# A change to a kernel

A Trainium2 kernel in raw Bass. Each change is traced through the code before it is run; then its result is given, and at the end why.

## The inputs

From the reference program:

~~~python
kernel_name = 'mk_gnn_resnorm_d1_gnn_r8_331a59'
~~~

The reference program's inputs, by name, type and shape:

~~~text
x: float32 [1250, 512]
src: int32 [40000]
dst: int32 [40000]
node_vec1: float32 [1250, 1]
L0_gnn_f_w1: float32 [64, 16]
L0_gnn_f_b1: float32 [16]
L0_gnn_f_w2: float32 [16, 16]
L0_gnn_f_b2: float32 [16]
L0_gnn_s1_w: float32 [4, 16, 512]
L0_gnn_s1_b: float32 [4, 512]
L0_gnn_b1_w: float32 [4, 16, 512]
L0_gnn_b1_b: float32 [4, 512]
L0_gnn_wq: float32 [4, 512, 512]
L0_gnn_bq: float32 [4, 512]
L0_gnn_wk: float32 [4, 512, 512]
L0_gnn_bk: float32 [4, 512]
L0_gnn_wv: float32 [4, 512, 512]
L0_gnn_bv: float32 [4, 512]
L0_gnn_wo: float32 [4, 512, 512]
L0_gnn_bo: float32 [4, 512]
L0_gnn_s2_w: float32 [4, 16, 512]
L0_gnn_s2_b: float32 [4, 512]
L0_gnn_b2_w: float32 [4, 16, 512]
L0_gnn_b2_b: float32 [4, 512]
L0_gnn_m_w1: float32 [4, 512, 512]
L0_gnn_m_b1: float32 [4, 512]
L0_gnn_m_w2: float32 [4, 512, 512]
L0_gnn_m_b2: float32 [4, 512]
~~~

## The kernel

This version passes the check below. Parts that the changes do not touch are left out, as marked.

~~~python
from contextlib import ExitStack
import concourse.bass as bass
from concourse import mybir
F32 = mybir.dt.float32
F32R = mybir.dt.float32r
F16 = mybir.dt.float16
BF16 = mybir.dt.bfloat16
I32 = mybir.dt.int32
ALU = mybir.AluOpType
ACT = mybir.ActivationFunctionType
AX_X = mybir.AxisListType.X
NODES = 1250
DIM = 512
EDGES = 40000
BLOCKS = 4
HEADS = 4
FREQS = 32
CONDS = 16
EPS = 1e-5
TILE = 125
TILES = NODES // TILE
PAIR = 2 * TILE
GROUPS = NODES // PAIR
KC = DIM // 128
HALF = 125
PARTS = 4
STEPS = EDGES // (PARTS * HALF)
MATS = 6
NEXT = 4
CUT = 7
STACK = 96
BANK = 512
COLS = [(0, 512), (512, 1024), (1024, NODES)]
QSCALE = float(DIM // HEADS) ** -0.5
BIG = 1e30
TWO_PI = 6.283185307179586
PI_HI = 6.28125
PI_MID = 0.0019350051879882812
PI_LO = TWO_PI - PI_HI - PI_MID
# ... lines 40 to 45 stand in the diff
def split_products(h, l, h2, l2):
    return [(h, h2), (h, l2), (l, h2)]
def gnn_kernel(nc, x, src, dst, node_vec, weights, stacks, bias_cols, f_w1, f_b1, f_w2, f_b2, consts, iota_row, out):
    ctx = ExitStack()
    with ctx:
        top = [1152]
        def size_of(shape, dt):
            size = 2 if dt in (F16, BF16) else 4
            for n in shape[1:]:
                size *= n
            return (size + 31) // 32 * 32
        def at(name, shape, dt, offset=None):
            if offset is None:
                offset, top[0] = top[0], top[0] + size_of(shape, dt)
            return nc.alloc_sbuf_tensor_at(name, shape, dt, offset=offset)
        def sem(name):
            return ctx.enter_context(nc.semaphore(name))
        x_sb = at("x_sb", [TILE, TILES, DIM], F32)
        cond_stack = at("cond_stack", [STACK, NODES], F32R)
        ident = at("ident", [128, 128], F32)
        bcol = at("bcol", [128, 3, BLOCKS, KC], F32)
        bq_scaled = at("bq_scaled", [128, BLOCKS, KC], F32)
        cond_group = at("cond_group", [STACK, PAIR], F32R)
        ones_stack = at("ones_stack", [64, TILE], F32R)
        stats = at("stats", [TILE, 2, 6], F32)
        mean_var = at("mean_var", [TILE, 2, 2], F32)
        var_eps = at("var_eps", [TILE, 2], F32)
        rstd = at("rstd", [TILE, 2], F32)
        minus_half = at("minus_half", [TILE, TILES], F32)
        row_max = at("row_max", [TILE, 8], F32)
        neg_max = at("neg_max", [TILE, 8], F32)
        den = at("den", [TILE, 8], F32)
        den_safe = at("den_safe", [TILE, 8], F32)
        rden = at("rden", [TILE, 8], F32)
        diag = at("diag", [TILE, 2, TILE], F32)
# ... lines 81 to 105 left out
        f_stats = at("f_stats", [TILE, TILES, 6], F32, vh_at + 14048)
        f_mean_var = at("f_mean_var", [TILE, TILES, 2], F32, vh_at + 14304)
        f_var = at("f_var", [TILE, TILES], F32, vh_at + 14400)
        f_rstd = at("f_rstd", [TILE, TILES], F32, vh_at + 14464)
        wh_at = top[0]
        w_hi = at("w_hi", [128, NEXT, KC, DIM], F32R)
        x0_sb = at("x0_sb", [TILE, TILES, DIM], F32, wh_at)
        wl_at = top[0]
        w_lo = at("w_lo", [128, NEXT, KC, DIM], F32R)
        pt = [at(f"pt{i}", [TILE, 2, 2, PAIR], F32R, wh_at + offset) for i, offset in enumerate((0, 4000, 13216, 17216))]
# ... lines 116 to 157 left out
        nv = setup("nv", [TILE, TILES], F32)
        phase = setup("phase", [TILE, TILES, FREQS], F32)
        turns = setup("turns", [TILE, TILES, FREQS], F32)
        emb = setup("emb", [TILE, TILES, 2 * FREQS], F32)
        emb_t = setup("emb_t", [2 * FREQS, NODES], F32)
        gate_z = setup("gate_z", [CONDS, NODES], F32)
        small = setup("small", [128, 2], F32)
        w1_sb = setup("w1_sb", [2 * FREQS, CONDS], F32)
        w2_sb = setup("w2_sb", [CONDS, STACK], F32)
        cond_f = setup("cond_f", [STACK, NODES], F32)
        gate_e = setup("gate_e", [CONDS, NODES], F32)
        gate_r = setup("gate_r", [CONDS, NODES], F32)
        stack_raw = at("stack_raw", [STACK, BLOCKS, DIM], F32, y_at)
        stack_r = at("stack_r", [STACK, BLOCKS, DIM], F32R, y_at + 8192)
        ps = ctx.enter_context(nc.psum_tensor("ps", [128, 8 * BANK], F32))
        T_BANK, O_BANK = 5, 7
        def bank(n, parts=128, cols=BANK, start=0):
            return ps[0:parts, n * BANK + start:n * BANK + start + cols]
        def tiles_of(n):
            return bank(n, 128, KC * TILE).rearrange("p (c n) -> p c n", c=KC)
        def chunks(start):
            cuts = [0] + [b * BANK - start for b in range(1, 9) if 0 < b * BANK - start < NODES] + [NODES]
            return list(zip(cuts, cuts[1:]))
        lnc_dram = nc.dram_tensor("lnc_dram", [TILES, TILE, NODES], F32, kind="Internal").ap()
        stk_dram = nc.dram_tensor("stk_dram", [CUT, BLOCKS + 1, STACK, DIM], F32, kind="Internal").ap()
        win_dram = nc.dram_tensor("win_dram", [TILES, 2], F32, kind="Internal").ap()
        by_pe = "mod_ps yt_ps h_ps s_ps pv_done wo_ps bc_ps m2_ps v_ps".split()
        by_dve = "y_done yl_done vl_done kl_done ttr_done xb_done ptl_done of_done xc_done hl_done rden_done".split()
        by_act = "hraw_done ct_copied noedge_ready".split()
        by_pool = "ol_done lnc_ready".split()
        s = {name: sem(name) for name in by_pe + by_dve + by_act + by_pool + (
            "consts_in nv_in edges_in w1_in x_in stack_in stack_hi stack_split stack_out "
            "phase_done reduced emb_ready emb_ps emb_t_ready z_ps z_ready e_ready e1_ready r_ready "
            "s_ready c_ps c_ready cond_ready bq_ready edge_float edge_ps edge_t_ready step_stat step_wide_ready bound_ps "
            "win_step win_out win_row_in scan_step win_ready const_ready zero_ready "
            "ct_ps cn_ps ln_ready lnc_out "
            "w_hi_done w_lo_done m_hi0_done m_hi1_done m_lo0_done m_lo1_done stk_a_in stk_b_in stk_c_in stk_d_in "
            "cg_ready stat_done mv_done vareps_done rstd_done z_done yh_done "
# ... lines 196 to 202 stand in the diff
        lnc_in = [sem(f"lnc{i}_in") for i in range(2)]
        block = ctx.enter_context(nc.Block())
        freqs = cst[0:TILE, 130:130 + FREQS]
        arange_p = cst[0:TILES, 164:164 + STEPS]
        win_lo, win_hi = cst[0:TILES, 128:129], cst[0:TILES, 129:130]
        idn = cst[:, 384:512]
        def tile_of(buffer, t):
            return buffer[:, bass.ds(t, 1), :].rearrange("p a d -> p (a d)")
        def tile_of_dram(buffer, t):
            return buffer[bass.ds(t, 1)].rearrange("a p d -> (a p) d")
        def wait_apart(engine, semaphore, value):
            engine.wait_ge(semaphore, value)
            engine.sem_inc(s["apart"], 1)
        def start_counts(engine, semaphores):
            for semaphore in semaphores:
                engine.sem_inc(semaphore, START)
        @block.sync
        def _(sp):
            sp.sem_inc(s["lnc_out"], 16)
            sp.sem_inc(s["stack_out"], 16)
            sp.dma_start(cst[:], consts).then_inc(s["consts_in"], 16)
            sp.dma_start(edge_int[:, 0], src.rearrange("(p j) -> p j", p=STEPS)).then_inc(s["edges_in"], 16)
            sp.dma_start(edge_int[:, 1], dst.rearrange("(p j) -> p j", p=STEPS)).then_inc(s["edges_in"], 16)
            sp.dma_start(nv[:], node_vec).then_inc(s["nv_in"], 16)
            sp.dma_start(iota[:], iota_row).then_inc(s["consts_in"], 16)
            sp.dma_start(w1_sb[:], f_w1).then_inc(s["w1_in"], 16)
            sp.dma_start(w2_sb[:], f_w2).then_inc(s["w1_in"], 16)
            sp.dma_start(small[0:CONDS, 0:1], f_b1).then_inc(s["w1_in"], 16)
            sp.dma_start(small[0:STACK, 1:2], f_b2).then_inc(s["w1_in"], 16)
            sp.dma_start(bcol[:].rearrange("p a b c -> p (a b c)"), bias_cols).then_inc(s["w1_in"], 16)
            sp.wait_ge(s["win_step"], 7)
            sp.dma_start(win_dram, win[:, 4:6]).then_inc(s["win_out"], 16)
            sp.wait_ge(s["win_out"], 16)
            sp.dma_start(win_row[:].rearrange("o t c -> o (t c)"),
                         win_dram.rearrange("t c -> (t c)").rearrange("(o n) -> o n", o=1)).then_inc(s["win_row_in"], 16)
# ... lines 238 to 241 left out
            sp.dma_start(x_sb[:], x.rearrange("(t p) d -> p t d", p=TILE)).then_inc(s["x_in"], 16)
# ... lines 243 to 246 left out
            with sp.Fori(0, CUT) as t:
# ... lines 248 to 252 left out
                sp.dma_start(stk_dram[bass.ds(t, 1), 0:BLOCKS].rearrange("a b r d -> (a r) b d"),
                             stack_r[:].bitcast(F32)).then_inc(s["stack_out"], 16)
                sp.dma_start(stk_dram[bass.ds(t, 1), BLOCKS].rearrange("a r d -> (a r) d"),
# ... lines 256 to 262 left out
            with sp.Fori(0, BLOCKS) as blk:
# ... lines 264 to 290 left out
            sp.wait_ge(s["w_lo_done"], NEXT * (BLOCKS + 1))
            sp.dma_start(x0_sb[:], x.rearrange("(t p) d -> p t d", p=TILE)).then_inc(s["x0_in"], 16)
            for t in range(TILES):
                sp.wait_ge(s["f_out"], t + 1)
                sp.dma_start(out[t * TILE:(t + 1) * TILE, :], x_sb[:, t, :]).then_inc(s["stored"], 16)
            sp.wait_ge(s["stored"], 16 * TILES)
        @block.tensor
        def _(pe):
# ... lines 299 to 301 left out
            for e in range(2):
                for part in range(PARTS):
                    mm = pe.transpose(bank(3 + e, HALF, STEPS, STEPS * part), edge_f[:, e, HALF * part:HALF * part + HALF],
# ... lines 305 to 311 left out
            for t in range(TILES):
                mm = pe.transpose(bank(t // 4, 2 * FREQS, TILE, TILE * (t % 4)), emb[:, t, :], idn[0:TILE, 0:TILE])
# ... lines 314 to 328 left out
            def window(t, first=False, read=False):
# ... lines 330 to 338 left out
                with pe.Fori(0, length) as k:
                    for part in range(PARTS):
                        pe.wait_ge(onehot_ready[part], base + k + 1)
                        for a, b in chunks(0):
                            mm = pe.matmul(ps[0:TILE, a:b], onehot_dst[:, part, :], onehot_src[:, part, a:b],
                                           start=False, stop=False)
                        mm.then_inc(onehot_used[part], 1)
# ... lines 346 to 379 left out
            def features(out_bank, col, wh, wl, y, f):
                steps = [(a[:, c, 128 * f:128 * f + 128], b[:, c, :]) for a, b in split_products(wh, wl, *y) for c in range(KC)]
                for i, (a, b) in enumerate(steps):
                    mm = pe.matmul(bank(out_bank, 128, PAIR, col), a, b, start=i == 0, stop=i == len(steps) - 1)
                return mm
            def rows(out_bank, h, l, j, wh, wl, bias):
                pe.matmul(bank(out_bank, TILE), ones_stack[:], bias, start=True, stop=False)
                steps = [(a[:, c, TILE * j:TILE * j + TILE], b[:, c, :]) for a, b in split_products(h, l, wh, wl) for c in range(KC)]
                for i, (a, b) in enumerate(steps):
# ... lines 389 to 393 left out
            with pe.Fori(0, BLOCKS) as blk:
                it0 = blk * GROUPS
# ... lines 396 to 408 left out
                def project_even(g, y):
# ... lines 410 to 415 left out
                    pe.wait_ge(s["xc_done"], START + 2 * it0)
# ... lines 417 to 434 left out
                pe.wait_ge(s["hraw_done"], START + 2 * it0)
# ... lines 436 to 440 left out
                def scores(it, h, j, i):
# ... lines 442 to 446 left out
                    for part, (a, b) in enumerate(split_products(q_hi, q_lo, k_hi, k_lo)):
                        mm = pe.matmul(ps[0:TILE, NODES * j + lo:NODES * j + hi], a[:, h, TILE * j:TILE * j + TILE],
                                       b[:, h, lo:hi], start=part == 0, stop=part == 2)
# ... lines 450 to 461 left out
                def weigh(it, h, dp):
# ... lines 463 to 468 left out
                    for i, (a, b) in enumerate(steps):
# ... lines 470 to 482 left out
                def attend(g, first, last):
                    it = blk * GROUPS + g
                    for h in range(HEADS):
# ... lines 486 to 495 left out
                        if h == 1 and not first:
                            pe.wait_ge(s["xb_done"], START + 2 * it)
# ... lines 498 to 520 left out
                        if h == 0 and not first:
                            pe.wait_ge(s["xb_done"], START + 2 * it - 1)
# ... lines 523 to 531 left out
                it = it0 + GROUPS - 1
# ... lines 533 to 539 left out
                pe.wait_ge(s["ql_done"], HEADS * it0 + 1)
                for i in range(3):
                    scores(it0, 0, 0, i)
                for i in range(3):
                    scores(it0, 0, 1, i)
# ... lines 545 to 553 left out
                for j in range(2):
                    output(it0 + GROUPS - 1, 6 + j, j)
# ... lines 556 to 565 left out
                def contract(g, h_hi=h_hi, h_lo=h_lo):
                    it = blk * GROUPS + g
                    pe.wait_ge(s["hh_done"], it + 1)
                    pe.wait_ge(s["hl_done"], START + it + 1)
                    for j in range(2):
                        pe.wait_ge(s["xc_done"], START + 2 * it + j - 1)
                        mm = rows(6 + j, h_hi, h_lo, j, m_hi[:, 1], m_lo[:, 1], stk_c[2][0:64, :])
                        mm.then_inc(s["m2_ps"], 1)
                def mlp(g, first, last):
                    n = GROUPS * (2 * blk + 1) + g + 1
                    if last:
                        pe.wait_ge(s["stk_a_in"], 16 * (blk + 2))
                        modulate(n, stk_a[:, 0, :], stk_a[:, 1, :])
                    else:
                        modulate(n, stk_c[0][:], stk_c[1][:])
                    hidden(g)
                    turn_rows(n)
                    if not first:
                        contract(g - 1)
                mlp(0, True, False)
                pe.wait_ge(s["xb_done"], START + 2 * GROUPS * (blk + 1))
                pe.wait_ge(s["m_hi1_done"], blk + 1)
                pe.wait_ge(s["m_lo1_done"], blk + 1)
                wait_apart(pe, s["stk_d_in"], 16 * (blk + 1))
                with pe.Fori(1, GROUPS - 1) as g:
                    mlp(g, False, False)
                mlp(GROUPS - 1, False, True)
                contract(GROUPS - 1, *h_last)
        @block.vector
        def _(dve):
            start_counts(dve, [s[name] for name in by_dve])
            dve.memset(ones_f[:], 1.0).then_inc(s["const_ready"], 1)
            dve.memset(zero10[:], 0.0).then_inc(s["const_ready"], 1)
            dve.memset(minus_half[:], -0.5).then_inc(s["const_ready"], 1)
            dve.memset(zeros[:], 0.0).then_inc(s["zero_ready"], 1)
            dve.wait_ge(s["edges_in"], 32)
            for e in range(2):
                dve.tensor_copy(edge_f[:, e], edge_int[:, e]).then_inc(s["edge_float"], 1)
            dve.wait_ge(s["edge_float"], 2)
            dve.tensor_reduce(step_stats[:, 0:1], edge_f[:, 1, :], AX_X, ALU.min).then_inc(s["step_stat"], 1)
            dve.tensor_reduce(step_stats[:, 1:2], edge_f[:, 1, :], AX_X, ALU.max).then_inc(s["step_stat"], 1)
            dve.wait_ge(s["step_stat"], 2)
            dve.wait_ge(s["const_ready"], 3)
# ... lines 609 to 635 stand in the diff
            dve.wait_ge(s["bound_ps"], 1)
            least, most = bank(6, TILES, STEPS), bank(6, TILES, STEPS, STEPS)
            then("scan_step", dve.tensor_scalar(win_a[:], least, win_hi, None, ALU.is_le))
            then("win_step", dve.scalar_tensor_tensor(out=win_rel[:], in0=most, scalar=win_lo, in1=win_a[:], op0=ALU.is_ge, op1=ALU.mult))
            then("scan_step", dve.scalar_tensor_tensor(out=win_first[:], in0=win_rel[:], scalar=-1000.0, in1=arange_p, op0=ALU.mult, op1=ALU.add))
            then("scan_step", dve.scalar_tensor_tensor(out=win_last[:], in0=arange_p, scalar=-999.0, in1=win_rel[:], op0=ALU.add, op1=ALU.mult))
            then("win_step", dve.tensor_reduce(win[:, 0:1], win_first[:], AX_X, ALU.min))
            then("win_step", dve.tensor_reduce(win[:, 1:2], win_last[:], AX_X, ALU.max))
            then("win_step", dve.tensor_scalar(win[:, 4:5], win[:, 0:1], float(STEPS - 1), None, ALU.min))
# ... lines 645 to 650 stand in the diff
            dve.tensor_scalar(bq_scaled[:], bcol[:, 0], QSCALE, None, ALU.mult).then_inc(s["bq_ready"], 1)
            dve.wait_ge(s["win_row_in"], 16)
            then("scan_step", dve.tensor_copy(win_scan[:, 2, :], win_row[:, :, 1]))
            then("scan_step", dve.tensor_tensor_scan(win_scan[:, 0, :], ones_f[0:1, 0:TILES], win_scan[:, 2, :], 0.0, ALU.mult, ALU.add))
            then("scan_step", dve.tensor_tensor(win_scan[:, 1, :], win_scan[:, 0, :], win_scan[:, 2, :], ALU.subtract))
            dve.tensor_copy(win_int[:, 0, :], win_row[:, :, 0]).then_inc(s["win_ready"], 1)
            dve.tensor_copy(win_int[:, 1, :], win_row[:, :, 1]).then_inc(s["win_ready"], 1)
            dve.tensor_copy(win_int[:, 2, :], win_scan[:, 1, :]).then_inc(s["win_ready"], 1)
            dve.wait_ge(s["win_ready"], 3)
            dve.wait_ge(s["edge_t_ready"], 2)
            def window(t):
                first = dve.value_load(win_int[0:1, 0, bass.ds(t, 1)], min_val=0, max_val=STEPS - 1)
                length = dve.value_load(win_int[0:1, 1, bass.ds(t, 1)], min_val=1, max_val=STEPS)
                base = dve.value_load(win_int[0:1, 2, bass.ds(t, 1)], min_val=0, max_val=STEPS * TILES)
                with dve.Fori(0, length) as k:
                    step = nc.s_assert_within(first + k, 0, STEPS - 1, skip_runtime_bounds_check_because="a window ends at the last step")
                    for part in range(PARTS):
                        wait_apart(dve, onehot_used[part], START + base + k)
                        dve.tensor_scalar(onehot_dst[:, part, :], iota[:, bass.ds(t * TILE, TILE)],
                                          dst_t[:, part, bass.ds(step, 1)], None, ALU.is_equal)
                        dve.tensor_scalar(onehot_src[:, part, :], iota[:],
                                          src_t[:, part, bass.ds(step, 1)], None, ALU.is_equal).then_inc(onehot_ready[part], 1)
            with dve.Fori(0, GROUPS) as t:
                window(t)
                wait_apart(dve, s["e1_ready"], 1)
                dve.reciprocal(gate_r[:, bass.ds(t * PAIR, PAIR)], gate_e[:, bass.ds(t * PAIR, PAIR)]).then_inc(s["r_ready"], 1)
            def statistics(n, g):
                for j in range(2):
                    dve.bn_stats(stats[:, j, :], tile_of(x_sb, 2 * g + j)).then_inc(s["stat_done"], 1)
# ... lines 680 to 698 stand in the diff
                                  y[0][:, :, TILE * j:TILE * j + TILE].bitcast(F32), ALU.subtract).then_inc(s["yl_done"], 1)
            dve.wait_ge(s["x_in"], 16)
            statistics(0, 0)
            with dve.Fori(GROUPS, TILES) as t:
                window(t)
            dve.wait_ge(s["stack_out"], 16 * (2 * CUT + 1))
            modulated(0, 0)
            for j in range(2):
                low_rows(0, Y[0], j)
            dve.wait_ge(s["lnc_out"], 16 * (TILES + 1))
            statistics(1, 1)
            with dve.Fori(0, BLOCKS) as blk:
                it0 = blk * GROUPS
                def low_keys(g, first_bank=6):
                    for i in range(2):
                        dve.wait_ge(s["kh_done"], 2 * (it0 + g) + i + 1)
                        for f in (2 * i, 2 * i + 1):
                            mm = dve.scalar_tensor_tensor(out=k_lo[:, f, bass.ds(g * PAIR, PAIR)], in0=bank(first_bank + i, 128, PAIR, PAIR * (f % 2)),
                                                          scalar=bcol[:, 1, bass.ds(blk, 1), f], in1=k_hi[:, f, bass.ds(g * PAIR, PAIR)].bitcast(F32),
                                                          op0=ALU.add, op1=ALU.subtract)
                        mm.then_inc(s["kl_done"], 1)
                def low_values(g, v_bank, j):
                    dve.wait_ge(s["vh_done"], 2 * (it0 + g) + j + 1)
                    dve.tensor_tensor(tile_of(v_lo, 2 * g + j), bank(v_bank, TILE), tile_of(v_hi, 2 * g + j).bitcast(F32),
                                      ALU.subtract).then_inc(s["vl_done"], 1)
                def high_queries(g, h):
                    dve.tensor_copy(q_hi[:, h, :], q_raw[:, h, bass.ds(g * PAIR, PAIR)]).then_inc(s["qh_done"], 1)
                def project(g, y, v_bank, last):
                    n = 2 * GROUPS * blk + g + 1
                    modulated(n, g + 1)
                    low_keys(g)
                    for j in range(2):
                        low_rows(n, y, j)
                    if not last:
                        statistics(n + 1, g + 2)
                    for j in range(2):
                        low_values(g, v_bank + j, j)
                wait_apart(dve, s["xc_done"], START + 2 * it0)
# ... lines 737 to 741 left out
                dve.wait_ge(s["q_done"], 2 * it0 + 2)
# ... lines 743 to 745 left out
                def masked_max(it, h, j):
                    n = 2 * h + j
                    if h == 0:
                        dve.wait_ge(lnc_in[j], 16 * (it + 1))
                    wait_apart(dve, s["s_ps"], START + 8 * it + n + 1)
                    dve.tensor_tensor_reduce(probs[n % PSLOTS][:], ps[0:TILE, NODES * j:NODES * j + NODES], lnc_sb[j][:],
                                             1.0, -BIG / 10, ALU.add, ALU.max, row_max[:, n:n + 1]).then_inc(s["ttr_done"], 1)
                    dve.wait_ge(s["ttr_done"], START + 8 * it + n + 1)
                    dve.tensor_scalar(neg_max[:, n:n + 1], row_max[:, n:n + 1], -1.0, None, ALU.mult).then_inc(s["negm_done"], 1)
                def low_probs(it, h, dp):
                    n = 5 * h + dp
                    dve.wait_ge(s["pth_done"], 5 * HEADS * it + n + 1)
                    dve.tensor_tensor(pt[n % TSLOTS][:, 1], bank(T_BANK + n % 2, TILE, 2 * PAIR).rearrange("p (e n) -> p e n", e=2),
                                      pt[n % TSLOTS][:, 0].bitcast(F32), ALU.subtract).then_inc(s["ptl_done"], 1)
                def normalise(it, h):
                    dve.wait_ge(s["bc_done"], HEADS * it + h + 1)
                    dve.wait_ge(s["ol_done"], START + HEADS * it + h)
                    dve.tensor_tensor(o_f[:], bank(O_BANK, 128, PAIR), rbc[:], ALU.mult).then_inc(s["of_done"], 1)
                def add_output(g, out_bank, j):
                    dve.wait_ge(s["wo_ps"], START + 2 * (it0 + g) + j + 1)
                    dve.tensor_tensor(tile_of(x_sb, 2 * g + j), bank(out_bank, TILE), tile_of(x_sb, 2 * g + j),
                                      ALU.add).then_inc(s["xb_done"], 1)
                def attend(g, first, last):
                    it = blk * GROUPS + g
                    for h in range(HEADS):
                        before = (it, h - 1) if h else None if first else (it - 1, HEADS - 1)
                        nxt = (it, h + 1) if h + 1 < HEADS else None if last else (it + 1, 0)
                        if nxt:
                            masked_max(*nxt, 0)
                        low_probs(it, h, 0)
                        dve.wait_ge(s["exp_done"], 8 * it + 2 * h + 2)
                        dve.tensor_scalar(den_safe[:, 2 * h:2 * h + 2], den[:, 2 * h:2 * h + 2], 1e-30, None, ALU.max).then_inc(s["densafe_done"], 1)
                        dve.wait_ge(s["densafe_done"], HEADS * it + h + 1)
                        dve.reciprocal(rden[:, 2 * h:2 * h + 2], den_safe[:, 2 * h:2 * h + 2]).then_inc(s["rden_done"], 1)
                        if before:
                            normalise(*before)
                        low_probs(it, h, 1)
                        low_probs(it, h, 2)
# ... lines 784 to 790 stand in the diff
                        low_probs(it, h, 4)
                        if h == 0 and not first:
                            add_output(g - 1, T_BANK + 1, 1)
                        if not last:
                            high_queries(g + 1, h)
                        elif h == HEADS - 2:
# ... lines 797 to 802 stand in the diff
                for j in range(2):
                    low_values(GROUPS - 1, 5 + j, j)
                attend(0, True, False)
                with dve.Fori(1, GROUPS - 1) as g:
                    attend(g, False, False)
# ... lines 808 to 813 stand in the diff
                dve.tensor_tensor(m_lo[:, 0], stage[0][:], m_hi[:, 0].bitcast(F32), ALU.subtract).then_inc(s["m_lo0_done"], 1)
                for j in range(2):
                    add_output(GROUPS - 1, 6 + j, j)
                dve.wait_ge(s["xb_done"], START + 2 * GROUPS * (blk + 1))
                def residual(g):
                    it = blk * GROUPS + g
                    for j in range(2):
                        dve.wait_ge(s["m2_ps"], START + 2 * it + j + 1)
                        dve.tensor_tensor(tile_of(x_sb, 2 * g + j), bank(6 + j, TILE), tile_of(x_sb, 2 * g + j),
                                          ALU.add).then_inc(s["xc_done"], 1)
                n1 = GROUPS * (2 * blk + 1)
                def split_hidden(g, h_hi=h_hi, h_lo=h_lo):
                    it = blk * GROUPS + g
                    dve.wait_ge(s["hraw_done"], START + 2 * it + 2)
                    dve.tensor_copy(h_hi[:], h_raw[:]).then_inc(s["hh_done"], 1)
                    dve.wait_ge(s["hh_done"], it + 1)
                    dve.tensor_tensor(h_lo[:], h_raw[:], h_hi[:].bitcast(F32), ALU.subtract).then_inc(s["hl_done"], 1)
                def mlp(g):
                    modulated(n1 + g + 1, g + 1)
                    for j in range(2):
                        low_rows(n1 + g + 1, y_c, j)
# ... lines 835 to 841 stand in the diff
                statistics(n1 + 2, 2)
                split_hidden(0)
                with dve.Fori(1, GROUPS - 2) as g:
                    mlp(g)
                modulated(n1 + GROUPS - 1, GROUPS - 1)
                for j in range(2):
                    low_rows(n1 + GROUPS - 1, y_c, j)
                dve.wait_ge(s["xc_done"], START + 2 * it0 + 2)
                statistics(n1 + GROUPS, 0)
                residual(GROUPS - 3)
                split_hidden(GROUPS - 2)
                modulated(n1 + GROUPS, 0)
                for j in range(2):
                    low_rows(n1 + GROUPS, Y[0], j)
                split_hidden(GROUPS - 1, *h_last)
                dve.wait_ge(s["xc_done"], START + 2 * it0 + 4)
                statistics(n1 + GROUPS + 1, 1)
                residual(GROUPS - 2)
# ... lines 860 to 872 stand in the diff
                dve.tensor_scalar(x_sb[:, t, :], x_sb[:, t, :], f_mean_var[:, t, 0:1], f_rstd[:, t:t + 1],
                                  ALU.subtract, ALU.mult).then_inc(s["f_out"], 1)
        @block.scalar
        def _(act):
            start_counts(act, [s[name] for name in by_act])
            for shift in range(2):
                act.wait_ge(s["reduced"], (7, 15)[shift])
                part = emb[:, :, FREQS * shift:FREQS * shift + FREQS]
                act.activation(part, part, ACT.Sin).then_inc(s["emb_ready"], 1)
            act.wait_ge(s["emb_ps"], 1)
            for i, n in enumerate((4, 4, 2)):
                act.activation(emb_t[:, 4 * TILE * i:4 * TILE * i + n * TILE], bank(i, 2 * FREQS, n * TILE),
                               ACT.Copy).then_inc(s["emb_t_ready"], 1)
            act.wait_ge(s["z_ps"], 1)
            act.wait_ge(s["w1_in"], 80)
            act.activation(gate_z[:], ps[0:CONDS, 3 * BANK:3 * BANK + NODES], ACT.Identity, bias=small[0:CONDS, 0:1]).then_inc(s["z_ready"], 1)
            act.wait_ge(s["z_ready"], 1)
            act.activation(gate_e[:], gate_z[:], ACT.Exp, scale=-1.0).then_inc(s["e_ready"], 1)
            def split_hi(turn, stage_n, matrix):
                act.wait_ge(stage_in[stage_n], 16 * (turn + 1))
                act.activation(matrix, stage[stage_n][:], ACT.Copy).then_inc(s["w_hi_done"], 1)
            def copy_counts(t):
                act.wait_ge(s["ct_ps"], t + 1)
                act.activation(ct_sb[:], ps[0:TILE, 0:NODES], ACT.Copy).then_inc(s["ct_copied"], 1)
            def log_counts(t):
                act.wait_ge(s["cn_ps"], t + 1)
                act.wait_ge(s["lnc_ready"], START + t)
                for i, n in enumerate((4, 4, 2)):
                    window = bank(3 + i, TILE, n * TILE).rearrange("p (a b) -> p a b", a=n)
                    mm = act.activation(ln_c[:, 4 * i:4 * i + n, :], window, ACT.Ln, bias=float(2.0 ** -60))
                mm.then_inc(s["ln_ready"], 1)
                for i, n in enumerate((4, 4, 2)):
                    window = bank(3 + i, TILE, n * TILE).rearrange("p (a b) -> p a b", a=n)
                    mm = act.activation(no_edge[:, 4 * i:4 * i + n, :], window, ACT.Relu, bias=BIG, scale=-BIG)
                mm.then_inc(s["noedge_ready"], 1)
# ... lines 908 to 942 left out
            with act.Fori(0, BLOCKS) as blk:
                it0 = blk * GROUPS
                def copy_queries(g, first_bank=4):
                    for i in range(2):
                        wait_apart(act, s["q_ps"], 2 * (it0 + g) + i + 1)
# ... lines 948 to 951 left out
                def high_keys(g, first_bank=6):
                    for i in range(2):
                        wait_apart(act, s["k_ps"], 2 * (it0 + g) + i + 1)
# ... lines 955 to 960 left out
                def rows_and_values(g, y, v_bank):
                    for j in range(2):
                        high_rows(2 * GROUPS * blk + g + 1, y, j)
                    for j in range(2):
                        wait_apart(act, s["v_ps"], START + 2 * (it0 + g) + j + 1)
# ... lines 966 to 1015 left out
                for j in range(2):
                    exponent(it0, 0, j)
                for j in range(2):
                    act.wait_ge(s["v_ps"], START + 2 * (it0 + GROUPS - 1) + j + 1)
# ... lines 1020 to 1024 left out
                n1 = GROUPS * (2 * blk + 1)
                copy_spread(it0 + GROUPS - 1, HEADS - 1)
                high_rows(n1, y_c, 0)
                high_output(it0 + GROUPS - 1, HEADS - 1)
                high_rows(n1, y_c, 1)
                for g in range(GROUPS):
# ... lines 1031 to 1038 left out
                    for j in range(2):
                        high_rows(n1 + g + 1, Y[0] if g == GROUPS - 1 else y_c, j)
# ... lines 1041 to 1043 left out
        def _(pool):
# ... lines 1045 to 1049 left out
            pool.tensor_scalar(gate_e[:], gate_e[:], 1.0, None, ALU.add).then_inc(s["e1_ready"], 1)
# ... lines 1051 to 1066 left out
            pool.tensor_tensor(gate_r[:], gate_r[:], gate_z[:], ALU.mult).then_inc(s["s_ready"], 1)
# ... lines 1068 to 1077 left out
            def deviation(n):
                wait_apart(pool, s["mv_done"], 2 * n + 2)
                pool.tensor_scalar(var_eps[:], mean_var[:, :, 1], EPS, None, ALU.add).then_inc(s["vareps_done"], 1)
# ... lines 1081 to 1088 left out
            with pool.Fori(0, BLOCKS) as blk:
                it0 = blk * GROUPS
                n0 = 2 * GROUPS * blk
                n1 = n0 + GROUPS
# ... lines 1093 to 1095 left out
                deviation(n1 - 1)
                condition(n1, 0)
                def low_queries(g, h):
                    pool.wait_ge(s["qh_done"], HEADS * (it0 + g) + h + 1)
                    pool.tensor_tensor(q_lo[:, h, :], q_raw[:, h, bass.ds(g * PAIR, PAIR)], q_hi[:, h, :].bitcast(F32), ALU.subtract).then_inc(s["ql_done"], 1)
                def low_output(it, h):
                    pool.wait_ge(s["oh_done"], HEADS * it + h + 1)
                    pool.wait_ge(s["wo_ps"], START + 2 * it)
                    pool.tensor_tensor(o_lo[:, h, :], o_f[:], o_hi[:, h, :].bitcast(F32), ALU.subtract).then_inc(s["ol_done"], 1)
                def attend(g, first, last):
                    it = blk * GROUPS + g
                    for h in range(HEADS):
                        before = (it, h - 1) if h else None if first else (it - 1, HEADS - 1)
                        pool.wait_ge(s["bc_ps"], START + HEADS * it + h)
                        wait_apart(pool, s["rden_done"], START + HEADS * it + h + 1)
                        for j in range(2):
                            mm = pool.tensor_scalar(diag[:, j, :], ident[0:TILE, 0:TILE], rden[:, 2 * h + j:2 * h + j + 1], None, ALU.mult)
                        mm.then_inc(s["diag_done"], 1)
                        if h == HEADS - 1 and last:
                            deviation(n1)
                        if before:
                            low_output(*before)
                        if not last:
                            low_queries(g + 1, h)
                for h in range(HEADS):
                    low_queries(0, h)
                attend(0, True, False)
                with pool.Fori(1, GROUPS - 1) as g:
                    attend(g, False, False)
                attend(GROUPS - 1, False, True)
                low_output(it0 + GROUPS - 1, HEADS - 1)
                condition(n1 + 1, 1)
                pool.wait_ge(s["m_hi1_done"], blk + 1)
                pool.tensor_tensor(m_lo[:, 1], stage[1][:], m_hi[:, 1].bitcast(F32), ALU.subtract).then_inc(s["m_lo1_done"], 1)
                for g in range(GROUPS):
                    deviation(n1 + g + 1)
# ... lines 1132 to 1137 stand in the diff
            pool.tensor_tensor(f_rstd[:], f_var[:], minus_half[:], ALU.pow).then_inc(s["f_rstd"], 1)
def kernel(**inputs):
    import numpy as np
    import concourse.bacc as bacc
    from concourse.bass_utils import run_bass_kernel_spmd
    a = {k.replace("L0_gnn_", ""): np.ascontiguousarray(v) for k, v in inputs.items()}
    f32 = np.float32
    def chunked(w):
        return w.reshape(KC, 128, DIM).transpose(1, 0, 2).reshape(128, KC * DIM)
    mats = [chunked(a[name][b]) for b in range(BLOCKS) for name in ("wq", "wk", "wv", "wo", "m_w1", "m_w2")]
    mats += mats[:NEXT]
    stacks = np.zeros((7, BLOCKS, 32, DIM), f32)
    for kind, (w, b) in enumerate((("s1_w", "s1_b"), ("b1_w", "b1_b"), (None, "bv"), (None, "bo"),
                                   ("s2_w", "s2_b"), ("b2_w", "b2_b"), (None, "m_b2"))):
        if w:
            stacks[kind, :, 0:CONDS] = a[w]
        stacks[kind, :, CONDS] = a[b]
    bias_cols = np.stack([a[n].reshape(BLOCKS, KC, 128) for n in ("bq", "bk", "m_b1")]).transpose(3, 0, 1, 2).reshape(128, -1)
    w2 = np.zeros((CONDS, STACK), f32)
    b2 = np.zeros((STACK, 1), f32)
    for i in range(3):
        w2[:, 32 * i:32 * i + CONDS] = a["f_w2"]
        b2[32 * i:32 * i + CONDS, 0] = a["f_b2"]
    b2[CONDS] = b2[32 + CONDS] = 1.0
    consts = np.zeros((128, 512), f32)
    consts[0:TILES, 128] = TILE * np.arange(TILES)
    consts[0:TILES, 129] = TILE * np.arange(TILES) + TILE - 1
    consts[:, 130:130 + FREQS] = np.arange(1, FREQS + 1, dtype=f32) * f32(2.0 * np.pi / 16)
    for kind in (0, 4):
        consts[[CONDS, 32 + CONDS, 64 + CONDS], 260 + kind] = 1.0
    consts[:, 164:164 + STEPS] = 1000.0 + np.arange(STEPS)
    consts[:, 384:512] = np.eye(128)
    arrays = {
        "x": a["x"], "src": a["src"], "dst": a["dst"], "node_vec": np.ascontiguousarray(a["node_vec1"].reshape(TILES, TILE).T),
        "weights": np.ascontiguousarray(np.stack(mats)), "stacks": stacks, "bias_cols": np.ascontiguousarray(bias_cols),
# ... lines 1173 to 1182 left out
~~~

## The check

Each version is built for the chip and then run in the instruction-level simulator with its race detector on. The run must end, and the outputs must be finite and agree with the reference within bounds. A version can fail by a data race, a semaphore race, a deadlock, NaN or inf, wrong values, a read of memory that it has not written, or a refusal by the build. The simulator fills memory that was never written with NaN and refuses most reads of bytes that still belong to an earlier tile.

## Change 1, to the kernel above

~~~diff
--- before.py
+++ after.py
@@ -40,6 +40,7 @@
 ROUND = 12582912.0
 SIN_MAX = 3.1415925
 START = 4
+EARLY = 6
 PSLOTS = 4
 TSLOTS = 4
 DPAIRS = TILES // 2
@@ -196,7 +197,7 @@
             "q_ps k_ps q_done kh_done vh_done "
             "qh_done ql_done negm_done exp_done tp_ps pth_done "
             "densafe_done diag_done bc_done oh_done "
-            "hh_done apart x0_in f_sum f_stat f_mv f_var f_rstd f_out stored").split()}
+            "hh_done apart x0_in f_sum f_early f_stat f_mv f_var f_rstd f_out stored").split()}
         onehot_ready = [sem(f"onehot_ready{i}") for i in range(PARTS)]
         onehot_used = [sem(f"onehot_used{i}") for i in range(PARTS)]
         stage_in = [sem(f"stage{i}_in") for i in range(2)]
@@ -609,27 +610,11 @@
             for c in range(2):
                 dve.tensor_scalar(step_wide[:, c, :], zero10[:], step_stats[:, c:c + 1], None, ALU.add).then_inc(s["step_wide_ready"], 1)
             dve.wait_ge(s["consts_in"], 32)
-            dve.wait_ge(s["nv_in"], 16)
-            for t in range(TILES):
-                mm = dve.tensor_scalar(phase[:, t, :], freqs, nv[:, t:t + 1], None, ALU.mult)
-            mm.then_inc(s["phase_done"], 1)
-            dve.wait_ge(s["phase_done"], 1)
             counts = {"reduced": 0, "win_step": 0, "scan_step": 0}
             def then(name, instruction):
                 counts[name] += 1
                 instruction.then_inc(s[name], 1)
                 dve.wait_ge(s[name], counts[name])
-            for shift in range(2):
-                part = emb[:, :, FREQS * shift:FREQS * shift + FREQS]
-                then("reduced", dve.tensor_scalar(turns[:], phase[:], 1.0 / TWO_PI, 0.25 * shift, ALU.mult, ALU.add))
-                then("reduced", dve.tensor_scalar(turns[:], turns[:], ROUND, None, ALU.add))
-                then("reduced", dve.tensor_scalar(turns[:], turns[:], -ROUND, None, ALU.add))
-                then("reduced", dve.scalar_tensor_tensor(out=part, in0=turns[:], scalar=-PI_HI, in1=phase[:], op0=ALU.mult, op1=ALU.add))
-                then("reduced", dve.scalar_tensor_tensor(out=part, in0=turns[:], scalar=-PI_MID, in1=part, op0=ALU.mult, op1=ALU.add))
-                then("reduced", dve.scalar_tensor_tensor(out=part, in0=turns[:], scalar=-PI_LO, in1=part, op0=ALU.mult, op1=ALU.add))
-                if shift:
-                    then("reduced", dve.tensor_scalar(part, part, TWO_PI / 4, None, ALU.add))
-                then("reduced", dve.tensor_scalar(part, part, SIN_MAX, -SIN_MAX, ALU.min, ALU.max))
             dve.wait_ge(s["edge_ps"], 1)
             for e, ends in enumerate((src_t, dst_t)):
                 dve.tensor_copy(ends[:], bank(3 + e, HALF, PARTS * STEPS).rearrange("p (h n) -> p h n", h=PARTS)).then_inc(s["edge_t_ready"], 1)
@@ -645,6 +630,22 @@
             then("win_step", dve.tensor_scalar(win[:, 2:3], win[:, 4:5], 1.0, None, ALU.add))
             then("win_step", dve.tensor_tensor(win[:, 3:4], win[:, 1:2], win[:, 2:3], ALU.max))
             then("win_step", dve.tensor_tensor(win[:, 5:6], win[:, 3:4], win[:, 4:5], ALU.subtract))
+            dve.wait_ge(s["nv_in"], 16)
+            for t in range(TILES):
+                mm = dve.tensor_scalar(phase[:, t, :], freqs, nv[:, t:t + 1], None, ALU.mult)
+            mm.then_inc(s["phase_done"], 1)
+            dve.wait_ge(s["phase_done"], 1)
+            for shift in range(2):
+                part = emb[:, :, FREQS * shift:FREQS * shift + FREQS]
+                then("reduced", dve.tensor_scalar(turns[:], phase[:], 1.0 / TWO_PI, 0.25 * shift, ALU.mult, ALU.add))
+                then("reduced", dve.tensor_scalar(turns[:], turns[:], ROUND, None, ALU.add))
+                then("reduced", dve.tensor_scalar(turns[:], turns[:], -ROUND, None, ALU.add))
+                then("reduced", dve.scalar_tensor_tensor(out=part, in0=turns[:], scalar=-PI_HI, in1=phase[:], op0=ALU.mult, op1=ALU.add))
+                then("reduced", dve.scalar_tensor_tensor(out=part, in0=turns[:], scalar=-PI_MID, in1=part, op0=ALU.mult, op1=ALU.add))
+                then("reduced", dve.scalar_tensor_tensor(out=part, in0=turns[:], scalar=-PI_LO, in1=part, op0=ALU.mult, op1=ALU.add))
+                if shift:
+                    then("reduced", dve.tensor_scalar(part, part, TWO_PI / 4, None, ALU.add))
+                then("reduced", dve.tensor_scalar(part, part, SIN_MAX, -SIN_MAX, ALU.min, ALU.max))
             dve.tensor_copy(ident[:], idn).then_inc(s["const_ready"], 1)
             dve.tensor_scalar(ones_stack[:], ones_f[0:64, 0:TILE], 1.0, None, ALU.mult).then_inc(s["const_ready"], 1)
             dve.wait_ge(s["w1_in"], 80)
@@ -680,19 +681,23 @@
                 for j in range(2):
                     wait_apart(dve, s["stat_done"], 2 * n + j + 1)
                     dve.bn_aggr(mean_var[:, j, :], stats[:, j, :]).then_inc(s["mv_done"], 1)
-            def modulated(n, g):
+            def scaled_rows(n, g):
                 dve.wait_ge(s["mv_done"], 2 * n + 2)
                 dve.wait_ge(s["yt_ps"], START + 2 * n)
                 for j in range(2):
                     dve.wait_ge(s["mod_ps"], START + 2 * n + j + 1)
                     dve.scalar_tensor_tensor(out=y_sb[:, j, :], in0=tile_of(x_sb, 2 * g + j), scalar=mean_var[:, j, 0:1],
                                              in1=bank(2 * j, TILE), op0=ALU.subtract, op1=ALU.mult).then_inc(s["z_done"], 1)
+            def shifted_rows(n):
                 for j in range(2):
                     dve.wait_ge(s["z_done"], 2 * n + j + 1)
                     if j == 0:
                         dve.wait_ge(s["rstd_done"], n + 1)
                     dve.scalar_tensor_tensor(out=y_sb[:, j, :], in0=y_sb[:, j, :], scalar=rstd[:, j:j + 1],
                                              in1=bank(2 * j + 1, TILE), op0=ALU.mult, op1=ALU.add).then_inc(s["y_done"], 1)
+            def modulated(n, g):
+                scaled_rows(n, g)
+                shifted_rows(n)
             def low_rows(n, y, j):
                 dve.wait_ge(s["yh_done"], 2 * n + j + 1)
                 dve.tensor_tensor(y[1][:, :, TILE * j:TILE * j + TILE], tiles_of(2 * j),
@@ -784,7 +789,7 @@
                         if nxt:
                             masked_max(*nxt, 1)
                         elif last:
-                            modulated(GROUPS * (2 * blk + 1), 0)
+                            scaled_rows(GROUPS * (2 * blk + 1), 0)
                         low_probs(it, h, 3)
                         if h == 0 and not first:
                             add_output(g - 1, T_BANK, 0)
@@ -797,6 +802,7 @@
                             dve.wait_ge(s["xb_done"], START + 2 * it0 + 2)
                             statistics(GROUPS * (2 * blk + 1), 0)
                     if last:
+                        shifted_rows(GROUPS * (2 * blk + 1))
                         normalise(it, HEADS - 1)
                 for j in range(2):
                     masked_max(it0, 0, j)
@@ -808,6 +814,8 @@
                 attend(GROUPS - 1, False, True)
                 for j in range(2):
                     low_rows(GROUPS * (2 * blk + 1), y_c, j)
+                dve.wait_ge(s["xb_done"], START + 2 * it0 + 4)
+                statistics(GROUPS * (2 * blk + 1) + 1, 1)
                 dve.wait_ge(stage_in[0], 16 * (NEXT // 2 + MATS // 2 * blk + 1))
                 dve.tensor_copy(m_hi[:, 0], stage[0][:]).then_inc(s["m_hi0_done"], 1)
                 dve.wait_ge(s["m_hi0_done"], blk + 1)
@@ -835,7 +843,6 @@
                     statistics(n1 + g + 2, g + 2)
                     residual(g - 1)
                     split_hidden(g)
-                statistics(n1 + 1, 1)
                 modulated(n1 + 1, 1)
                 for j in range(2):
                     low_rows(n1 + 1, y_c, j)
@@ -860,13 +867,16 @@
                 residual(GROUPS - 1)
             dve.wait_ge(s["x0_in"], 16)
             dve.wait_ge(s["xc_done"], START + 2 * GROUPS * BLOCKS)
+            for t in range(EARLY, TILES):
+                dve.tensor_tensor(x_sb[:, t, :], x_sb[:, t, :], x0_sb[:, t, :], ALU.add).then_inc(s["f_sum"], 1)
+            for t in (*range(EARLY, TILES), *range(EARLY)):
+                if t < EARLY:
+                    dve.wait_ge(s["f_early"], t + 1)
+                else:
+                    dve.wait_ge(s["f_sum"], t - EARLY + 1)
+                dve.bn_stats(f_stats[:, t, :], x_sb[:, t, :]).then_inc(s["f_stat"], 1)
+            dve.wait_ge(s["f_stat"], TILES)
             for t in range(TILES):
-                dve.tensor_tensor(x_sb[:, t, :], x_sb[:, t, :], x0_sb[:, t, :], ALU.add).then_inc(s["f_sum"], 1)
-            for t in range(TILES):
-                dve.wait_ge(s["f_sum"], t + 1)
-                dve.bn_stats(f_stats[:, t, :], x_sb[:, t, :]).then_inc(s["f_stat"], 1)
-            for t in range(TILES):
-                dve.wait_ge(s["f_stat"], t + 1)
                 dve.bn_aggr(f_mean_var[:, t, :], f_stats[:, t, :]).then_inc(s["f_mv"], 1)
             dve.wait_ge(s["f_rstd"], 1)
             for t in range(TILES):
@@ -1132,6 +1142,10 @@
                     condition(n1 + g + 2, (2, 3, 4, 0, 1)[g])
                     if g < NEXT:
                         split_lo(NEXT * (blk + 1) + g + 1, g % 2, w_lo[:, g], w_hi[:, g])
+            pool.wait_ge(s["x0_in"], 16)
+            pool.wait_ge(s["xc_done"], START + 2 * GROUPS * (BLOCKS - 1) + EARLY)
+            for t in range(EARLY):
+                pool.tensor_tensor(x_sb[:, t, :], x_sb[:, t, :], x0_sb[:, t, :], ALU.add).then_inc(s["f_early"], 1)
             pool.wait_ge(s["f_mv"], TILES)
             pool.tensor_scalar(f_var[:], f_mean_var[:, :, 1], EPS, None, ALU.add).then_inc(s["f_var"], 1)
             pool.wait_ge(s["f_var"], 1)
~~~

### Trace

1. Inventory, in diff order.
 - `EARLY = 6`, and one new semaphore, `f_early`.
 - The `phase`/`reduced` block moves on the vector queue from before `edge_ps` to after the seventh `win_step`.
 - `modulated` splits into `scaled_rows` (x_sb, mean_var, banks 0 and 2, y_sb, z_done) and `shifted_rows` (rstd, banks 1 and 3, y_sb, y_done).
 - In the last `attend`, h = 3, only `scaled_rows` stays in place; `shifted_rows` goes after the head loop, before `normalise`.
 - `statistics(n1+1, 1)` moves ahead of the `m_hi` copy, behind a wait on xb_done.
 - At the end the vector engine adds x0 to tiles 6 to 9 (f_sum), and bn_stats runs over 6..9 and then 0..5.
 - Pool adds x0 to tiles 0 to 5 (f_early).

2. Moved phase block. Do its counts still fit? Shift 0 has 7 `then` calls and shift 1 has 8, so `reduced` ends at 15, which matches scalar's `(7, 15)`. The `win_step` calls number 7, matching `sp.wait_ge(s["win_step"], 7)`. `counts` and `then` are still defined first. `consts_in` 32 is still waited before, and the `nv_in` wait travels with the block. The vector engine now waits for `bound_ps` before producing emb. The tensor queue prints the edge transposes before the emb transposes; the place of the bound transposes falls in lines left out, and nothing printed puts them behind emb.

3. Split modulation. Can banks 1 and 3 be overwritten in the gap? Between the halves the vector engine runs `low_probs(it, 3, 3)` and `(it, 3, 4)`, which read banks 5 and 6. The row transposes land in `tiles_of(2*j)`, banks 0 and 2, and work on the finished y. `shifted_rows` keeps its waits on z_done and `rstd_done >= n + 1`. Pool's `deviation(n1)` comes after the h = 3 diagonal, needing `rden_done` for h = 3, which the vector engine issues before `low_probs(it, h, 1)`. No circle there. Scalar's printed order puts `high_rows(n1, y_c, 0)` after `copy_spread`, which suits the later y_done; the tensor lines around it are left out.

4. Moved statistics. For block 0 the wait is `xb_done >= 4 + 0 + 4 = 8`, meaning tiles 0 to 3 have received their attention output; tiles 2 and 3 are read. `attend(1)` and `attend(2)` did those adds earlier on the same queue. Could bn_aggr overwrite `mean_var` while Pool's `deviation(n1)` reads it? `shifted_rows(n1)` has already waited for rstd_done n1+1, so that read is over. Could the new rstd overwrite one still being read? `low_rows(n1, ...)` waits on yh_done, downstream of the transposed y. The counts run n1, n1+1, n1+2 without a gap. This closes.

5. Final sums, counts. f_sum reaches 4; the waits for t = 6..9 are 1..4. f_early reaches 6; the waits for t = 0..5 are 1..6. f_stat reaches 10 and `wait_ge(s["f_stat"], TILES)` covers every f_stats slot. Pool's add has three fp32 SBUF operands and no PSUM, which the Trainium skill's PSUM page requires of that engine. x0_sb is 10 × 512 × 4 = 20480 bytes per partition, its bytes guarded by x0_in on both engines. SP starts that DMA at w_lo_done 20, which Pool's own earlier `split_lo` calls reach, so Pool does not wait on itself.

6. Pool's gate on x_sb. It reads `pool.wait_ge(s["xc_done"], START + 2 * GROUPS * (BLOCKS - 1) + EARLY)`, which is 4 + 30 + 6 = 40. In block 3, it0 = 15 and xc_done enters at 34. The loop `Fori(1, GROUPS - 2)` takes g = 1 and 2: residual(0) gives 36, residual(1) gives 38. Then `residual(GROUPS - 3)`, residual(2), gives 39 and 40. So 40 truly means that tiles 0 to 5 hold their final residual: the read-after-write side closes.

7. Write-after-read side: does the vector engine still read tiles 0 to 5 after xc_done = 40? The queue after residual(2) is:
 - `split_hidden(GROUPS - 2)`
 - `modulated(n1 + GROUPS, 0)`
 - `low_rows`
 - `split_hidden(GROUPS - 1, *h_last)`
 - `statistics(n1 + GROUPS + 1, 1)`
 - residual(3) and residual(4)

 These sit inside `Fori(0, BLOCKS)` with no condition, so block 3 runs them too, `modulated(n1 + GROUPS, 0)`, its `low_rows` and `statistics(n1 + GROUPS + 1, 1)` preparing a block that never comes. `scaled_rows(n1+5, 0)` reads `tile_of(x_sb, 0)` and tile 1. `statistics(n1+6, 1)` runs `bn_stats(stats[:, j, :], tile_of(x_sb, 2 * g + j))` on tiles 2 and 3. All four reads follow the increment to 40. Before the change the same adds ran on the vector queue behind xc_done 4 + 40 = 44.

8. Does another Pool wait order those reads before Pool's writes? Pool's last trip, g = 4, has `deviation(n1 + 5)`, needing mv_done `2*(n1+5)+2`; `statistics(n1+5, 0)` satisfies it before residual(2). Then comes `condition(n1 + 6, 1)`, whose body is left out. Pool's next deviation, n1+6, would need the mv_done of the tile 2 and 3 statistics, but it belongs to a following block and is not executed after block 3. After the loop only x0_in and xc_done remain. x0_in depends in print on w_lo_done 20, reached in trip g = 3, and on the DMA. Neither carries the completion of `statistics(n1+6, 1)`.

9. Can the overlap occur in practice? `scaled_rows(n1+5)` waits on mod_ps for n1+5. If Pool's condition needs that modulation to have consumed `cond_group`, both engines are released near the same point. Pool then writes `x_sb[:, 0, :]` in place while the vector engine may be reading tiles 0 and 1. Tiles 2 and 3 come later still on the vector queue, behind low_rows and a hidden split, while Pool needs only a few adds to reach them. The Trainium skill's overview says that the engines run in parallel and order only through semaphores, so the DMA's duration is no order. The disturbed results (y and mean_var for a fifth block) reach no output, so values and finiteness are unlikely to show it.

10. Forecast. The phase move, the split modulation and the moved statistics hold as printed, with some tensor lines unseen. The fault met first is Pool's in-place add on x_sb tiles 0 to 3, against the vector engine's trailing look-ahead reads in block 3, ordered by no printed wait. A data race is expected.

Verdict before the run: it fails with a data race (chance of passing: 9 in 100).

### Result

The version failed with a data race.

~~~text
RaceCondition: Single-core race (core 0)
WRITE(x_sb_49) without proper synchronization with prior op READ(x_sb_49) which is DVE instruction #2620, but this WRITE is only synchronized with DVE instructions through #2617.
Prior Instruction I-4975 : DVE TensorScalarPtr wait:S[mod_ps]>=R[DVE_tmp_4972] out=[dt.float32@y_sb_104_set:[[1024, 125], [1, 512]]] in=[dt.float32@x_sb_49_set:[[5120, 125], [1, 512]], dt.float32@mean_var_57_set:[[4, 125], [1, 1]], dt.float32@ps_set:[[4096, 125], [1, 512]]] op0=AluOpType.subtract reverse0=False op1=AluOpType.mult reverse1=False apply_transpose=False is_tensor_scalar_addr=False is_scalar_tensor_tensor=True is_tensor_tensor_scan=False negate_second_output=False  update:S[z_done]++1
Current Instruction I-6880 :  PL TensorTensor wait:S[xc_done]>=40 out=[dt.float32@x_sb_49_set:[[5120, 125], [1, 512]]] in=[dt.float32@x_sb_49_set:[[5120, 125], [1, 512]], dt.float32@x0_sb_94_set:[[5120, 125], [1, 512]]] op=AluOpType.add  update:S[f_early]++1
Prior Instruction Traceback:
  File 
~~~

## Trying a fix

Steps 7 and 8 found this fault. Prior I-4975 is the DVE `scaled_rows` read of `x_sb`, #2620. The current Pool add waits for `xc_done` 40 and is ordered only through #2617. Pool must also wait for the look-ahead statistics, n = 41, at `mv_done` 84.

~~~diff
--- before.py
+++ after.py
@@ -1145,4 +1145,5 @@
             pool.wait_ge(s["x0_in"], 16)
             pool.wait_ge(s["xc_done"], START + 2 * GROUPS * (BLOCKS - 1) + EARLY)
+            pool.wait_ge(s["mv_done"], 2 * (2 * GROUPS * BLOCKS + 1) + 2)
             for t in range(EARLY):
                 pool.tensor_tensor(x_sb[:, t, :], x_sb[:, t, :], x0_sb[:, t, :], ALU.add).then_inc(s["f_early"], 1)
~~~

The last `statistics` call raises `mv_done` to 84, behind the `scaled_rows` reads of tiles 0 and 1 and its own reads of tiles 2 and 3. It needs `rstd_done` 41, which Pool issues before this wait, so no printed circle forms. A count too high would deadlock, but the calls run from n = 0 to 41 with two increments each. A second fault in the final sums could still show; the printed counts there close. Chance of passing: 90 in 100.

The patched version passed the check.

The run confirms that the `mv_done` count of 84 is reached and that the race is gone; the patched version was not run on a chip. The patch cures the fault and gives up only the overlap of Pool's adds with the vector work queued up to the last look-ahead statistics. The cause's "Pool must also wait for the look-ahead statistics" is too strong: `xc_done` 41, later on the vector queue, would order the reads as well.

## Why change 1 failed

The deciding rule is the message's: a write must be synchronised with every earlier read of its bytes by another engine. A count that proves the last write of a tile says nothing of reads queued behind it. Before the change, the adds stood on the vector engine's own queue, behind the look-ahead reads and a wait for `xc_done` 44.

The Trainium skill's overview page says that engines synchronise only through semaphores, so a chip could overlap the two. The torn values feed a block that never runs, so the printed lines show no output that they would change (not run).

The trace in hindsight. The forecast was right, and steps 6 to 8 decided it. The result settles step 8's doubt: no left-out Pool line orders the read. The patched version, which keeps the phase move, the split modulation and the moved statistics, settles steps 2 to 4 for the check, although step 2 and part of step 3 rested on left-out tensor lines. Step 9's overlap in time, and its view that values stay unaffected, remain not run.

To carry over. When work on a buffer moves to another engine behind an earlier semaphore count, list the first engine's instructions queued after that count, look-ahead reads of the last loop trip included, and check that each one that touches the same bytes, or in PSUM the same bank and quadrant, is ordered by some wait against the moved work, unless both only read them and the buffer is not in PSUM.
